# A change to a kernel

A Trainium2 kernel in raw Bass. Each change is traced through the code before it is run; then its result is given, and at the end why.

## The inputs

From the reference program:

~~~python
kernel_name = 'mk_flamingo_gated_d1_seqx_r8_e5e71d'
~~~

The reference program's inputs, by name, type and shape:

~~~text
x: float32 [32, 128, 128]
ctx_2048: float32 [32, 128, 256]
mask_BxS2_fk1: float32 [32, 128]
g_xattn: float32 [1]
g_ffn: float32 [1]
L0_xattn_W_src: float32 [256, 256]
L0_xattn_b_src: float32 [256]
L0_xattn_W_tgt: float32 [128, 128]
L0_xattn_b_tgt: float32 [128]
L0_xattn_W_out: float32 [128, 256]
L0_xattn_b_out: float32 [128]
L0_ffn_router_w: float32 [8, 128]
L0_ffn_w1: float32 [8, 128, 512]
L0_ffn_w2: float32 [8, 512, 128]
~~~

## The kernel

This version passes the check below. Parts that the changes do not touch are left out, as marked.

~~~python
from contextlib import ExitStack
import concourse.bass as bass
from concourse import mybir
F32 = mybir.dt.float32
BF16 = mybir.dt.bfloat16
U32 = mybir.dt.uint32
I32 = mybir.dt.int32
F32R = mybir.dt.float32r
ALU = mybir.AluOpType
ACT = mybir.ActivationFunctionType
AX = mybir.AxisListType
BATCH = 32
T = 128
D = 128
SRC = 256
FCH = SRC // 128
HEADS = 8
HD = D // HEADS
HALF = HEADS // 2
# ... lines 20 to 23 left out
GROUP = 4
GROUPS = BATCH // GROUP
EPS = 1e-5
# ... lines 27 to 39 stand in the diff
REGION = CAP + 128
PICKS = 2 * BATCH * T
RING = 8
XRING = 4
LAG_UP = 1
LAG_DOWN = 2
SLOTS = PICKS // 128 + EXPERTS - 1
# ... lines 47 to 61 stand in the diff
    n = GROUP * g + (k - lag)
    if isinstance(n, int) and not 0 <= n < BATCH:
        return None
    return n
def group(g, lag):
    n = g - lag
    if isinstance(n, int) and not 0 <= n < GROUPS:
        return None
    return n
def outbox(G):
    shared = GROUPS - LAG_ROUTE
    if not isinstance(G, int) or G <= shared:
# ... lines 74 to 89 left out
def wait(eng, sem, value):
    if not isinstance(value, int) or value > 0:
        eng.wait_ge(sem, value)
def gated_cross_attention_moe(nc, x, ctxT, mask, weights, vectors, w1, w2, ident_c, tables_c,
                              integers_c, rows, picked, out):
    with ExitStack() as stack:
        def sb(name, shape, dt=F32):
            return stack.enter_context(nc.sbuf_tensor(name, shape, dt))
        def bank(name, cols=512):
            return stack.enter_context(nc.psum_tensor(name, [128, cols], F32))
        def sem(name):
            return stack.enter_context(nc.semaphore(name))
        ident = sb("ident", [128, 128])
        tables = sb("tables", [128, HEADS + SLOTS + EXPERTS + 128 + EXPERTS * EXPERTS])
        headmask = tables[:, 0:HEADS]
# ... lines 105 to 112 left out
        ones_b = sb("ones_b", [128, 128], BF16)
# ... lines 114 to 121 left out
        bqry = wts[:, FCH * SRC + 3 * D + 129:FCH * SRC + 3 * D + 130]
# ... lines 123 to 126 left out
        wout_g = sb("wout_g", [128, 2, D])
        bout_g = sb("bout_g", [128, D])
        tgates = sb("tgates", [128, 2])
# ... lines 130 to 136 stand in the diff
        minus_half = sb("minus_half", [128, GROUP])
        xs = sb("xs", [128, BATCH, D])
# ... lines 139 to 152 stand in the diff
        onT = sb("onT", [128, GROUP, T])
        st1 = sb("st1", [128, GROUP, 6])
        mv1 = sb("mv1", [128, GROUP, 2])
# ... lines 156 to 180 left out
        before = sb("before", [128, EXPERTS], BF16)
# ... lines 182 to 203 left out
        w1c = sb("w1c", [128, 2, HID])
        yo = sb("yo", [128, RING, D])
        hid = probT[:, :, 0:HCH, :]
# ... lines 207 to 214 stand in the diff
        ps_tail = bank("ps_tail")
        ps_y = [ps_proj, ps_o]
        ps_x = [ps_xT, ps_tail]
        s_ident = sem("s_ident")
        s_wts = sem("s_wts")
        s_tables = sem("s_tables")
        s_ints = sem("s_ints")
        s_mask0 = sem("s_mask0")
        s_mask = sem("s_mask")
# ... lines 224 to 227 left out
        s_zero = sem("s_zero")
        s_pool0 = sem("s_pool0")
        s_gate = sem("s_gate")
        s_setup = sem("s_setup")
        s_ones = sem("s_ones")
# ... lines 233 to 239 stand in the diff
        s_ln1 = sem("s_ln1")
        s_rs1 = sem("s_rs1")
        s_mr1 = sem("s_mr1")
# ... lines 243 to 245 left out
        s_xnT = sem("s_xnT")
        s_proj = sem("s_proj")
        s_k = sem("s_k")
# ... lines 249 to 261 stand in the diff
        s_rsum = sem("s_rsum")
        s_on = sem("s_on")
        s_onTp = sem("s_onTp")
# ... lines 265 to 294 left out
        s_yb = [sem(f"s_yb{i}") for i in range(GROUPS)]
# ... lines 296 to 304 left out
        PAD_ROWS = 3
        x_v = x.rearrange("b t d -> t b d")
        out_v = out.rearrange("b t d -> t b d")
# ... lines 308 to 315 stand in the diff
            return ap.rearrange("p (h s) -> p h s", h=HALF)
        def seqs(ap):
            return ap.rearrange("p (b s) -> p b s", b=GROUP)
        def experts_of(engine, first, count):
            at = (slot_exp[0:1, first:first + count] if isinstance(first, int)
                  else slot_exp[0:1, bass.ds(first, count)])
            _, values = nc.values_load_multi_w_load_instructions(
                at, engines=[engine], min_val=0, max_val=EXPERTS - 1,
                skip_runtime_bounds_check_because="the plan takes the minimum with the last expert")
            return [bass.ds(v, 1) for v in values]
        block = stack.enter_context(nc.Block())
        @block.sync
        def _(sp):
            def row_of(at, highest):
                return nc.values_load(
                    at, engines=[mybir.EngineType.SP], min_val=0, max_val=highest,
                    skip_runtime_bounds_check_because="no expert has more than CAP rows, and no "
                    "slot past an expert's last one starts behind SPARE slots of zeros")
            sp.dma_start(xs[:, 0:GROUP, :], x_v[:, 0:GROUP, :]).then_inc(s_x, 16)
            sp.dma_start(ident[:, :], ident_c).then_inc(s_ident, 16)
            sp.dma_start(wts[:, :], weights).then_inc(s_wts, 16)
            sp.dma_start(vecs[:, :], vectors.broadcast_to([128, D + 2])).then_inc(s_wts, 16)
            for b in range(2):
# ... lines 339 to 356 stand in the diff
                    sp.dma_start(xs[:, bass.ds(GROUP * (g + 1), GROUP), :],
                                 x_v[:, bass.ds(GROUP * (g + 1), GROUP), :]).then_inc(s_x, 16)
                    wait(sp, s_mask, 16 * (g - 1))
                    sp.dma_start(maskbc[:, bass.ds(GROUP * T * (g + 1), GROUP * T)],
                                 mask_v[:, bass.ds(GROUP * T * (g + 1), GROUP * T)]
                                 .broadcast_to([128, GROUP * T])).then_inc(s_mask, 16)
                for b in range(GROUP):
                    sp.wait_ge(s_proj, GROUP * g + (b - GROUP + 1))
# ... lines 365 to 384 stand in the diff
            sp.wait_ge(s_pad0, 2)
            sp.dma_start(rows[EXPERTS * REGION:EXPERTS * REGION + 128 * SPARE, :]
                         .rearrange("(i p) c -> p i c", p=128),
                         padrow[:, :].unsqueeze(1).broadcast_to([128, SPARE, ROW])).then_inc(s_pads, 16)
            sp.wait_ge(s_plan, PAD_ROWS)
            for e in range(EXPERTS):
                r = row_of(pad_row[0:1, e:e + 1], EXPERTS * REGION - 128)
                sp.dma_start(rows[bass.ds(r, 128), :], padrow[:, :]).then_inc(s_pads, 16)
            sp.wait_ge(s_plan, PLAN)
            first = [row_of(slot_row[0:1, r:r + 1], (EXPERTS + 1) * REGION - 128) for r in range(RING)]
            sp.wait_ge(s_pads, 16 * (1 + EXPERTS))
            for i, used in (outbox(GROUPS - 2), outbox(GROUPS - 1)):
                sp.wait_ge(s_send[i], SEND * (used + 1))
            for r in range(RING):
                sp.dma_start(xg[:, r, :], rows[bass.ds(first[r], 128), :]).then_inc(f_load[r], 16)
            def load(j, r):
                at = row_of(slot_row[0:1, j:j + 1] if isinstance(j, int)
                            else slot_row[0:1, bass.ds(j, 1)], (EXPERTS + 1) * REGION - 128)
                sp.wait_ge(f_send[r], 2 * (j - r))
                sp.dma_start(xg[:, r, :], rows[bass.ds(at, 128), :]).then_inc(f_load[r], 16)
            with sp.Fori(1, SLOTS // RING) as q:
# ... lines 406 to 409 left out
            for r in range(RING):
                sp.wait_ge(f_send[r], 16 * len(range(r, SLOTS, RING)))
            for G in range(GROUPS):
                sp.dma_start(yb[G], picked_v[:, GROUP * G:GROUP * (G + 1), :, :]).then_inc(s_yb[G], 16)
            sp.wait_ge(s_out, 16 * GROUPS)
# ... lines 415 to 423 stand in the diff
                if k == 1 and G is not None:
                    pool.wait_ge(s_ln1, G + 1)
# ... lines 426 to 430 left out
                    nc.gpsimd.tensor_tensor(mr1[:, :], nm1[:, :], rs1[:, :], ALU.mult).then_inc(s_mr1, 1)
                G = group(g, LAG_OUT)
                if k == 2 and G is not None:
                    pool.wait_ge(s_ln2, G + 1)
                    wait(pool, s_x2n, GROUP * G)
                    nc.gpsimd.tensor_tensor(rs2[:, :], ve2[:, :], minus_half[:, :],
# ... lines 437 to 449 stand in the diff
                    pool.wait_ge(s_pos, POS * G + POS)
                    pool.wait_ge(s_rt, ROUTE * G + ROUTE)
                    pool.wait_ge(s_xr, 2 * G + 2)
                    settled()
                    for t in SENDS[k]:
                        pick, b = divmod(t, GROUP)
                        nc.gpsimd.indirect_dma_start(
                            out=rows, out_offset=bass.IndirectOffsetOnAxis(
                                ap=posi[:, i, pick, b:b + 1], axis=0),
                            in_=xr[:, i, pick, b, :], in_offset=None).then_inc(s_send[i], 16)
                G = group(g, 0)
                if k == 3 and G is not None:
                    if isinstance(g, int) and g == 0:
                        pool.wait_ge(s_setup, 3)
                        pool.wait_ge(s_tables, 32)
                    pool.wait_ge(s_xn, GROUP * G + GROUP)
                    nc.gpsimd.tensor_tensor(
                        xs[:, bass.ds(GROUP * G, GROUP), :], xs[:, bass.ds(GROUP * G, GROUP), :],
                        bout_g[:, :].unsqueeze(1).broadcast_to([128, GROUP, D]),
                        ALU.add).then_inc(s_xb, 1)
# ... lines 470 to 494 left out
        def _(act):
            act.wait_ge(s_wts, 32)
            nc.scalar.activation(tgates[:, :], gates, ACT.Tanh).then_inc(s_gate, 1)
            def normalise(G, seqs_of):
                for b in seqs_of:
                    nc.scalar.activation(
                        xn[:, b, :], xs[:, bass.ds(GROUP * G + b, 1), :].rearrange("p o d -> p (o d)"),
                        ACT.Identity, bias=mr1[:, b:b + 1], scale=rs1[:, b:b + 1]).then_inc(s_xn, 1)
            def step(g, k):
                n = sequence(g, k, LAG_PROJ)
                if n is not None:
                    act.wait_ge(s_xT, n + 1)
# ... lines 507 to 520 stand in the diff
                    wait(act, s_oproj, G)
                    nc.scalar.activation(flat(onT[:, :, :]), ps_tail[:, :], ACT.Copy).then_inc(s_onT, 1)
# ... lines 523 to 551 stand in the diff
                    wait(act, s_lg, G)
                    nc.scalar.activation(flat(x2nT[:, :, :]), ps_tail[:, :],
                                         ACT.Copy).then_inc(s_x2nT, 1)
                n = sequence(g, k, LAG_PV)
                if n is not None:
                    act.wait_ge(s_pv, n + 1)
                    wait(act, s_o, n)
                    nc.scalar.activation(flat(oT[:, :, :]), ps_o[:, 0:2 * T], ACT.Copy).then_inc(s_oT, 1)
                G = group(g, LAG_ROUTE)
                if k == 2 and G is not None:
                    act.wait_ge(s_rt, ROUTE * G + 2)
                    nc.scalar.activation(flat(lexp[:, :, :]), flat(lcen[:, :, :]),
                                         ACT.Exp).then_inc(s_lexp, 1)
                G = group(g, LAG_ROUTE)
                if k == 3 and G is not None:
                    box, used = outbox(G)
                    wait(act, s_send[box], SEND * used)
                    for i in range(2):
                        nc.scalar.activation(xr[:, box, i, :, 0:D], x2n[:, :, :],
                                             ACT.Copy).then_inc(s_xr, 1)
# ... lines 572 to 581 left out
            def work(q, r):
                j = slot_of(q, r, 0)
                if j is not None:
                    act.wait_ge(f_xT, j + 1)
                    wait(act, f_up, j - XRING + 1)
                    nc.scalar.activation(xt[:, r % XRING, :], ps_x[r % 2][:, 0:128],
                                         ACT.Copy).then_inc(f_xt, 1)
# ... lines 589 to 601 left out
        def _(dve):
# ... lines 603 to 607 left out
            def statistics(G, s, st, mv, ve, nm, done, used):
                wait(dve, used, GROUP * G)
                settled()
                for b in range(GROUP):
                    nc.vector.bn_stats(st[:, b, :], xs[:, bass.ds(GROUP * G + b, 1), :]
# ... lines 613 to 618 left out
                nc.vector.tensor_scalar(nm[:, :], mv[:, :, 0], -1.0, None, ALU.mult).then_inc(done[0], 1)
                nc.vector.tensor_scalar(ve[:, :], mv[:, :, 1], EPS, None, ALU.add).then_inc(done[1], 1)
            def early_setup():
                dve.wait_ge(s_gate, 1)
                nc.vector.tensor_scalar(flat(wout_g[:, :, :]), wout, tgates[:, 0:1], None,
# ... lines 624 to 650 stand in the diff
                def then(ins):
                    at[0] += 1
# ... lines 653 to 655 left out
                def per_expert(ap):
                    return ap.unsqueeze(2).broadcast_to([128, GROUP, EXPERTS])
                def first():
                    logits = seqs(ps_tail[:, :])[:, :, 0:EXPERTS]
                    dve.wait_ge(s_lg, G + 1)
                    then(nc.vector.tensor_reduce(lmax[:, :], logits, AX.X, ALU.max))
                    done(1)
                    then(nc.vector.tensor_tensor(lcen[:, :, :], logits, per_expert(lmax[:, :]),
                                                 ALU.subtract))
# ... lines 665 to 706 left out
            def label(G):
                box, used = outbox(G)
                wait(dve, s_send[box], SEND * used)
                nc.vector.tensor_copy(
                    xr[:, box, :, :, D + 1].bitcast(I32),
                    dest[:, bass.ds(GROUP * G, GROUP), :].rearrange("p b k -> p k b")).then_inc(s_rt, 1)
                dve.wait_ge(s_rt, ROUTE * G + 21)
                nc.vector.tensor_tensor(
                    xr[:, box, :, :, D].rearrange("p k b -> p b k"), topp[:, :, :],
                    tw[:, :].unsqueeze(2).broadcast_to([128, GROUP, 2]), ALU.mult).then_inc(s_rt, 1)
                dve.wait_ge(s_rt, ROUTE * G + ROUTE)
            def place_picks(G):
                dve.wait_ge(s_rank, G + 1)
                nc.vector.tensor_tensor(
                    place[:, :, :], ps_tail[:, 0:GROUP * EXPERTS].rearrange("p (b e) -> p b e", b=GROUP),
                    regions[:, :].unsqueeze(1).broadcast_to([128, GROUP, EXPERTS]),
                    ALU.add).then_inc(s_pos, 1)
            def position(G):
                dve.wait_ge(s_pos, POS * G + 1)
                nc.vector.tensor_tensor(
                    placed[:, :, :, :], sel[:, :, :, :],
                    place[:, :, :].unsqueeze(1).broadcast_to([128, 2, GROUP, EXPERTS]),
                    ALU.mult).then_inc(s_pos, 1)
                nc.vector.tensor_tensor(before[:, :], before[:, :], picks[:, :], ALU.add).then_inc(s_pos, 1)
                dve.wait_ge(s_pos, POS * G + 2)
                nc.vector.tensor_reduce(pos[:, :, :], placed[:, :, :, :], AX.X, ALU.add).then_inc(s_pos, 1)
# ... lines 733 to 736 left out
            def plan():
                at = [0]
                def then(ins):
                    at[0] += 1
                    ins.then_inc(s_plan, 1)
                    dve.wait_ge(s_plan, at[0])
# ... lines 743 to 755 left out
                then(nc.vector.tensor_tensor(
                    past[:, :, :], iota[:, 0:SLOTS].unsqueeze(2).broadcast_to([128, SLOTS, EXPERTS]),
                    ends[:, :].unsqueeze(1).broadcast_to([128, SLOTS, EXPERTS]), ALU.is_ge))
                then(nc.vector.tensor_tensor(
                    gone[:, :, :], past[:, :, :],
                    nslots[:, :].unsqueeze(1).broadcast_to([128, SLOTS, EXPERTS]), ALU.mult))
                then(nc.vector.tensor_reduce(sexp[:, :], past[:, :, :], AX.X, ALU.add))
                then(nc.vector.tensor_reduce(sgone[:, :], gone[:, :, :], AX.X, ALU.add))
                then(nc.vector.tensor_tensor(srow[:, :], iota[:, 0:SLOTS], sgone[:, :], ALU.subtract))
                then(nc.vector.tensor_scalar(sgone[:, :], srow[:, :], 128.0, None, ALU.mult))
                then(nc.vector.scalar_tensor_tensor(slot_row[:, :], sexp[:, :], float(REGION),
                                                    sgone[:, :], ALU.mult, ALU.add))
                then(nc.vector.tensor_scalar(slot_exp[:, :], sexp[:, :], float(EXPERTS - 1), None,
                                             ALU.min))
                assert at[0] == PLAN
            parts = []
# ... lines 772 to 784 stand in the diff
                    o3 = ps_o[:, 0:2 * T].rearrange("p (h c) -> p h c", c=VPAD)
                    dve.wait_ge(s_o, n + 1)
# ... lines 787 to 790 left out
                    nc.vector.tensor_tensor(
                        on[:, (k - LAG_O) % GROUP, :].rearrange("p (h c) -> p h c", c=HD),
                        o3[:, :, 0:HD], rsum[:, r, :].unsqueeze(2).broadcast_to([128, HEADS, HD]),
# ... lines 794 to 830 stand in the diff
                G = group(g, LAG_ROUTE)
                if k == 3 and G is not None:
# ... lines 833 to 835 left out
                G = group(g, LAG_OUT)
                if k == 3 and G is not None:
# ... lines 838 to 841 left out
                    for b in range(GROUP):
                        nc.vector.tensor_scalar(
                            x2n[:, b, :],
                            xs[:, bass.ds(GROUP * G + b, 1), :].rearrange("p o d -> p (o d)"),
                            nm2[:, b:b + 1], rs2[:, b:b + 1], ALU.add, ALU.mult).then_inc(s_x2n, 1)
# ... lines 847 to 851 left out
                if k == 1 and G is not None:
# ... lines 853 to 855 left out
                    nc.vector.tensor_tensor(x4, seqs(ps_tail[:, :]), x4, ALU.add).then_inc(s_x2, 1)
# ... lines 857 to 870 left out
            def work(q, r):
                j = slot_of(q, r, 0)
                if r == 0 and j is not None:
                    first = RING * q
# ... lines 875 to 882 left out
                if j is not None:
# ... lines 884 to 886 left out
                    nc.vector.tensor_scalar(yo[:, i, :], ps_y[i % 2][:, 0:D], xg[:, i, D:D + 1], None,
                                            ALU.mult).then_inc(f_y, 1)
            each_slot(dve, work)
            for G in range(GROUPS):
                x4 = xs[:, GROUP * G:GROUP * (G + 1), :]
                dve.wait_ge(s_yb[G], 16)
                nc.vector.tensor_tensor(x4, x4, yb[G][:, :, 0, :], ALU.add).then_inc(s_y1, 1)
                dve.wait_ge(s_y1, G + 1)
                nc.vector.tensor_tensor(x4, x4, yb[G][:, :, 1, :], ALU.add).then_inc(s_y2, 1)
        @block.tensor
        def _(pe):
            pe.wait_ge(s_setup, 1)
# ... lines 899 to 904 stand in the diff
                    pe.wait_ge(s_xn, n + 1)
# ... lines 906 to 924 stand in the diff
                    wait(pe, s_pos, POS * (G - 2) + 1)
                    for b in range(GROUP):
                        last = nc.tensor.transpose(ps_tail[:, b * T:(b + 1) * T], on[:, b, :], ident[:, :])
                    last.then_inc(s_onTp, 1)
                n = sequence(g, k, LAG_O)
                if n is not None:
                    pe.wait_ge(s_oT, n + 1)
# ... lines 932 to 947 stand in the diff
                    b = (k - LAG_PROJ) % GROUP
                    pe.wait_ge(s_xnT, n + 1)
                    pe.wait_ge(s_ctx[b], 16 * g)
                    wait(pe, s_xo, n)
                    for c in range(FCH):
                        nc.tensor.matmul(ps_proj[:, 0:T], wsrc[:, c, 0:D], ctxs[:, b, c, :],
                                         start=(c == 0), stop=(c == FCH - 1))
                    nc.tensor.matmul(ps_proj[:, T:2 * T], wtgt, xnT[:, r, :], start=True, stop=True)
                    for c in range(FCH):
                        nc.tensor.matmul(ps_proj[:, 2 * T:3 * T], ctxs[:, b, c, :], wsrc[:, c, D:2 * D],
                                         start=(c == 0), stop=(c == FCH - 1))
                    nc.tensor.matmul(ps_proj[:, 3 * T:4 * T], xnT[:, r, :], wout_g[:, 0, :],
                                     start=True, stop=True).then_inc(s_proj, 1)
                G = group(g, LAG_ROUTE)
                if k == 0 and G is not None:
                    pe.wait_ge(s_x2n, GROUP * G + GROUP)
                    pe.wait_ge(s_onT, min(G + 2, GROUPS) if isinstance(G, int) else G + 2)
                    wait(pe, s_pos, POS * (G - 1) + 1)
                    for b in range(GROUP):
                        last = nc.tensor.transpose(ps_tail[:, b * T:(b + 1) * T], x2n[:, b, :], ident[:, :])
                    last.then_inc(s_x2Tp, 1)
                G = group(g, LAG_OUT)
                if k == 1 and G is not None:
                    pe.wait_ge(s_onT, G + 1)
                    wait(pe, s_x2nT, G)
                    for b in range(GROUP):
                        last = nc.tensor.matmul(ps_tail[:, b * D:(b + 1) * D], onT[:, b, :],
                                                wout_g[:, 1, :], start=True, stop=True)
                    last.then_inc(s_oproj, 1)
                G = group(g, LAG_ROUTE)
                if k == 2 and G is not None:
                    pe.wait_ge(s_x2nT, G + 1)
                    wait(pe, s_x2, min(G + 2, GROUPS) if isinstance(G, int) else G + 2)
                    wait(pe, s_pos, POS * (G - 1) + 1)
                    for b in range(GROUP):
                        last = nc.tensor.matmul(ps_tail[:, b * 128:(b + 1) * 128], x2nT[:, b, :],
                                                router, start=True, stop=True)
                    last.then_inc(s_lg, 1)
                n = sequence(g, k, LAG_PV)
                if n is not None:
# ... lines 988 to 994 stand in the diff
                        q = h % HALF
                        last = nc.tensor.matmul(
                            ps_o[VPAD * q:VPAD * (q + 1), (h // HALF) * T:(h // HALF + 1) * T],
                            vals[:, (k - LAG_PV) % 4, h, :], probT[:, r, h, :], start=True, stop=True)
                    last.then_inc(s_pv, 1)
                G = group(g, LAG_ROUTE)
# ... lines 1001 to 1007 stand in the diff
                        left = GROUP - 1 - b
                        nc.tensor.matmul(
                            ps_tail[:, EXPERTS * (b + 1):EXPERTS * GROUP], ones_b[:, :],
                            sel_b[:, b, :].unsqueeze(1).broadcast_to([128, left, EXPERTS]),
                            start=False, stop=False)
                    nc.tensor.matmul(ps_tail[:, 0:GROUP * EXPERTS], ones_b[:, :],
                                     before[:, :].unsqueeze(1).broadcast_to([128, GROUP, EXPERTS]),
                                     start=False, stop=True).then_inc(s_rank, 1)
            each_step(pe, step)
            pe.wait_ge(s_pos, POS * GROUPS)
            nc.tensor.matmul(ps_tail[:, 0:EXPERTS], ones_b[:, :], before[:, :], start=True,
# ... lines 1019 to 1022 left out
            def work(q, r):
                if r == 0:
                    first = RING * q - LAG_DOWN if not isinstance(q, int) or q > 0 else 0
# ... lines 1026 to 1033 left out
                if j is not None:
                    pe.wait_ge(f_load[r], 2 * (j - r) + 16)
                    wait(pe, f_xt, j - 1)
                    nc.tensor.transpose(ps_x[r % 2][:, 0:128], xg[:, r, 0:D], ident[:, :]).then_inc(f_xT, 1)
                j = slot_of(q, r, LAG_UP)
                if j is not None:
# ... lines 1040 to 1043 left out
                    for c in range(HCH):
                        last = nc.tensor.matmul(
# ... lines 1046 to 1048 left out
                    last.then_inc(f_up, 1)
                j = slot_of(q, r, LAG_DOWN)
                if j is not None:
# ... lines 1052 to 1055 left out
                    for c in range(HCH):
                        last = nc.tensor.matmul(ps_y[i][:, 0:D], hid[:, i, c, :],
                                                w2s[:, e, c, :].rearrange("p o d -> p (o d)"),
                                                start=(c == 0), stop=(c == HCH - 1))
                    last.then_inc(f_down, 1)
# ... lines 1061 to 1101 left out
~~~

## The check

Each version is built for the chip and then run in the instruction-level simulator with its race detector on. The run must end, and the outputs must be finite and agree with the reference within bounds. A version can fail by a data race, a semaphore race, a deadlock, NaN or inf, wrong values, a read of memory that it has not written, or a refusal by the build. The simulator fills memory that was never written with NaN and refuses most reads of bytes that still belong to an earlier tile. The race detector takes semaphore waits and drains, with what follows from them, as order. Queue order serves between TensorE's matmuls and transposes, except in the row-tile case below; on another engine it does not order a compute instruction's write after an earlier compute instruction's read, whatever the distance. It also counts as data races, when nothing orders them, two engines on one PSUM bank and 32-partition quadrant, reads included; two matmuls from different row tiles of one tiling mode into one bank and quadrant; and two Pool instructions in which different Q7 cores both read or both write the same 16 partitions, the cores being counted from each operand's start partition. A wait on an engine's compute instruction covers its earlier compute instructions. Most reads of SBUF or PSUM bytes last written under another tensor's name are refused, padding included.

## Change 1, to the kernel above

~~~diff
--- before.py
+++ after.py
@@ -27,13 +27,13 @@
 SCALE = float(HD) ** -0.5
 MASKED = 1e30
 LAG_PROJ = 4
-LAG_SCORE = 6
+LAG_SCORE = 5
+LAG_ST = 6
 LAG_PV = 7
 LAG_O = 8
 LAG_OUT = 3
 LAG_ROUTE = 4
 LAG_SEND = 5
-STEADY = LAG_SEND
 DRAINED = GROUPS + LAG_SEND
 ROW = D + 2
 CAP = BATCH * T
@@ -47,15 +47,9 @@
 SPARE = SLOTS - PICKS // 128
 NOWHERE = 1 << 20
 SENDS = (range(0, 3), range(3, 6), range(6, 8), range(0))
-LATE_MAX = (2,)
+KQ = 4
 def each_step(eng, body):
-    for g in range(STEADY):
-        for k in range(GROUP):
-            body(g, k)
-    with eng.Fori(STEADY, GROUPS) as g:
-        for k in range(GROUP):
-            body(g, k)
-    for g in range(GROUPS, DRAINED):
+    for g in range(DRAINED):
         for k in range(GROUP):
             body(g, k)
 def sequence(g, k, lag):
@@ -130,7 +124,11 @@
         w1s = sb("w1s", [128, EXPERTS, HID])
         w2s = sb("w2s", [128, EXPERTS, HCH, D])
         maskbc = sb("maskbc", [128, BATCH * T])
-        maskrow = sb("maskrow", [1, BATCH * T])
+        maskn = sb("maskn", [BATCH, T])
+        pen = sb("pen", [128, BATCH * T], BF16)
+        pencol = sb("pencol", [128, BATCH])
+        parity = sb("parity", [128, 2])
+        negident = sb("negident", [128, 128], F32R)
         scratch = sb("scratch", [128, 32])
         pscratch = sb("pscratch", [128, 32])
         ascratch = sb("ascratch", [128, 2])
@@ -139,14 +137,13 @@
         ctxs = sb("ctxs", [128, GROUP, FCH, T])
         xn = sb("xn", [128, GROUP, D])
         xnT = sb("xnT", [128, 2, T])
-        kT = sb("kT", [128, 2, T])
-        qT = sb("qT", [128, 2, 2, T])
-        kblk = sb("kblk", [128, 2, HEADS, T])
+        kT = sb("kT", [128, KQ, T])
+        qT = sb("qT", [128, KQ, T])
+        keo = sb("keo", [128, KQ, 2, T])
+        qeo = sb("qeo", [128, KQ, 2, T])
         vals = sb("vals", [128, 4, HEADS, VPAD])
-        prob = sb("prob", [128, 2, HEADS, T])
         probT = sb("probT", [128, 2, HEADS, T])
-        rowmax = sb("rowmax", [128, 2, HEADS])
-        nmax = sb("nmax", [128, 2, HALF])
+        rowmax = sb("rowmax", [128, KQ, HEADS], F32R)
         oT = sb("oT", [128, 2, T])
         rsum = sb("rsum", [128, 2, HEADS])
         on = sb("on", [128, GROUP, D])
@@ -207,8 +204,8 @@
         yb = [half.rearrange("p (g b k d) -> p g b k d", b=GROUP, k=2, d=D)[:, g]
               for half in (w1s[:, :, :].rearrange("p e h -> p (e h)"), maskbc[:, :])
               for g in range(GROUPS // 2)]
-        ps_score = [bank("ps_score0"), bank("ps_score1")]
-        ps_pT = [bank("ps_pT0"), bank("ps_pT1")]
+        ps_pair = bank("ps_pair", 4 * 512).rearrange("p (i c) -> p i c", i=4)
+        ps_score = [ps_pair[:, 0, :], ps_pair[:, 1, :]]
         ps_xT = bank("ps_xT")
         ps_proj = bank("ps_proj")
         ps_o = bank("ps_o")
@@ -233,7 +230,8 @@
         s_bias = sem("s_bias")
         s_pad0 = sem("s_pad0")
         s_pen = sem("s_pen")
-        s_penal = [sem(f"s_penal{i}") for i in range(2)]
+        s_maskT = sem("s_maskT")
+        s_pencol = sem("s_pencol")
         s_late = sem("s_late")
         s_st1 = sem("s_st1")
         s_nm1 = sem("s_nm1")
@@ -249,13 +247,12 @@
         s_q = sem("s_q")
         s_v = sem("s_v")
         s_xo = sem("s_xo")
-        s_kb = sem("s_kb")
+        s_keo = sem("s_keo")
+        s_qeo = sem("s_qeo")
         s_sc = sem("s_sc")
         s_max = sem("s_max")
-        s_cen = sem("s_cen")
+        s_st = sem("s_st")
         s_exp = sem("s_exp")
-        s_pT = sem("s_pT")
-        s_pTs = sem("s_pTs")
         s_pv = sem("s_pv")
         s_oT = sem("s_oT")
         s_o = sem("s_o")
@@ -308,8 +305,7 @@
         picked_v = picked.rearrange("(b t k) d -> t b k d", t=T, k=2)
         mask_v = mask.rearrange("b t -> (b t)").unsqueeze(0)
         M0 = 2 * GROUP * T
-        ROWS = (slice(0, 64), slice(64, 128))
-        OTHER = (64, 0)
+        PAIRS = [slice(32 * i, 32 * i + 32) for i in range(HEADS // 2)]
         def flat(ap):
             return ap.rearrange("p a b -> p (a b)")
         def heads(ap):
@@ -339,18 +335,12 @@
                 sp.dma_start(ctxs[:, b, :, :], ctxT[:, b, :, :]).then_inc(s_ctx[b], 16)
             sp.dma_start(maskbc[:, 0:M0], mask_v[:, 0:M0].broadcast_to([128, M0])).then_inc(s_mask0, 16)
             sp.dma_start(tables[:, :], tables_c).then_inc(s_tables, 16)
-            sp.dma_start(maskrow[:, :], mask_v).then_inc(s_tables, 16)
+            sp.dma_start(maskn[:, :], mask).then_inc(s_tables, 16)
             for b in range(2, GROUP):
                 sp.dma_start(ctxs[:, b, :, :], ctxT[:, b, :, :]).then_inc(s_ctx[b], 16)
             sp.wait_ge(s_x, 16)
             sp.dma_start(xs[:, GROUP:2 * GROUP, :], x_v[:, GROUP:2 * GROUP, :]).then_inc(s_x, 16)
             sp.dma_start(integers[:, :], integers_c).then_inc(s_ints, 16)
-            def penalise(n, r):
-                sp.wait_ge(s_kb, n + 1)
-                for h in range(2):
-                    sp.dma_start(kblk[OTHER[h]:OTHER[h] + 1, r, HALF * h:HALF * (h + 1), :],
-                                 maskrow[:, bass.ds(T * n, T)].unsqueeze(1).broadcast_to([1, HALF, T])
-                                 ).then_inc(s_penal[r], 16)
             def loads(g, more=True, experts=False):
                 if more:
                     sp.wait_ge(s_x, 16 * (g + 1))
@@ -365,20 +355,16 @@
                     sp.dma_start(ctxs[:, b, :, :],
                                  ctxT[:, bass.ds(GROUP * g + b, 1), :, :]
                                  .rearrange("p o c t -> p (o c) t")).then_inc(s_ctx[b], 16)
-                    penalise(GROUP * (g - 1) + b, b % 2)
                     if experts:
                         e = EXPERTS // GROUP * b
                         sp.dma_start(w1s[:, e:e + EXPERTS // GROUP, :],
                                      w1[e:e + EXPERTS // GROUP, :, :].rearrange("e d h -> d e h")
                                      ).then_inc(s_w1, 16)
-            sp.wait_ge(s_pen, 1)
             loads(1)
             loads(2, experts=True)
             with sp.Fori(3, GROUPS - 1) as g:
                 loads(g)
             loads(GROUPS - 1, more=False)
-            for b in range(GROUP):
-                penalise(GROUP * (GROUPS - 1) + b, b % 2)
             for e in range(EXPERTS):
                 sp.dma_start(w2s[:, e, :, :], w2[e, :, :].rearrange("(c p) d -> p c d", p=128)
                              ).then_inc(s_ffnw, 16)
@@ -415,9 +401,8 @@
         @block.gpsimd
         def _(pool):
             nc.gpsimd.memset(minus_half[:, :], -0.5).then_inc(s_zero, 1)
-            nc.gpsimd.memset(qT[:, :, :, :], 0.0).then_inc(s_zero, 1)
             nc.gpsimd.memset(vals[:, :, :, :], 0.0).then_inc(s_zero, 1)
-            pool.wait_ge(s_zero, 3)
+            pool.wait_ge(s_zero, 2)
             nc.gpsimd.memset(vals[:, :, :, HD:HD + 1], 1.0).then_inc(s_pool0, 1)
             def step(g, k):
                 G = group(g, 0)
@@ -437,13 +422,27 @@
                                             ALU.pow).then_inc(s_rs2, 1)
                 n = sequence(g, k, LAG_PROJ)
                 if n is not None:
-                    r = (k - LAG_PROJ) % 2
+                    r = (k - LAG_PROJ) % KQ
+                    if isinstance(n, int) and n == 0:
+                        pool.wait_ge(s_late, 2)
                     pool.wait_ge(s_k, n + 1)
-                    wait(pool, s_sc, 2 * (n - 1))
+                    wait(pool, s_sc, n - 3)
                     nc.gpsimd.tensor_tensor(
-                        kblk[:, r, :, :], kT[:, r, :].unsqueeze(1).broadcast_to([128, HEADS, T]),
-                        headmask.unsqueeze(2).broadcast_to([128, HEADS, T]),
-                        ALU.mult).then_inc(s_kb, 1)
+                        keo[:, r, :, :], kT[:, r, :].unsqueeze(1).broadcast_to([128, 2, T]),
+                        parity[:, :].unsqueeze(2).broadcast_to([128, 2, T]), ALU.mult).then_inc(s_keo, 1)
+                    pool.wait_ge(s_q, n + 1)
+                    wait(pool, s_st, n - 3)
+                    nc.gpsimd.tensor_tensor(
+                        qeo[:, r, :, :], qT[:, r, :].unsqueeze(1).broadcast_to([128, 2, T]),
+                        parity[:, :].unsqueeze(2).broadcast_to([128, 2, T]), ALU.mult).then_inc(s_qeo, 1)
+                G = group(g, 1)
+                if k == 0 and G is not None:
+                    if isinstance(G, int) and G == 0:
+                        pool.wait_ge(s_mask0, 16)
+                    wait(pool, s_mask, 16 * (G - 1))
+                    cols = bass.ds(GROUP * T * G, GROUP * T)
+                    nc.gpsimd.tensor_scalar(pen[:, cols], maskbc[:, cols], -1.0, MASKED,
+                                            ALU.add, ALU.mult).then_inc(s_pen, 1)
                 G = group(g, LAG_SEND)
                 if SENDS[k] and G is not None:
                     i = outbox(G)[0]
@@ -507,14 +506,17 @@
                     wait(act, s_proj, n - 1)
                     nc.scalar.activation(xnT[:, (k - LAG_PROJ) % 2, :], ps_xT[:, 0:T],
                                          ACT.Copy).then_inc(s_xnT, 1)
-                n = sequence(g, k, LAG_PV)
-                if n is not None:
-                    r = (k - LAG_PV) % 2
+                n = sequence(g, k, LAG_ST)
+                if n is not None:
+                    r = (k - LAG_ST) % 2
+                    if isinstance(n, int) and n == 0:
+                        act.wait_ge(s_pencol, 1)
+                    act.wait_ge(s_st, n + 1)
                     wait(act, s_pv, n - 1)
-                    for h in range(2):
-                        act.wait_ge(s_pT, 2 * n + (h + 1))
-                        nc.scalar.activation(flat(probT[:, r, HALF * h:HALF * (h + 1), :]),
-                                             ps_pT[h][:, :], ACT.Copy).then_inc(s_pTs, 1)
+                    nc.scalar.activation(
+                        probT[:, r, :, :].rearrange("p (i a) t -> p i (a t)", a=2),
+                        ps_pair[:, :, r * 256:(r + 1) * 256], ACT.Exp, scale=SCALE,
+                        bias=pencol[:, bass.ds(n, 1)]).then_inc(s_exp, 1)
                 G = group(g, LAG_OUT)
                 if k == 0 and G is not None:
                     act.wait_ge(s_onTp, G + 1)
@@ -523,29 +525,14 @@
                 n = sequence(g, k, LAG_PROJ)
                 if n is not None:
                     act.wait_ge(s_proj, n + 1)
-                    wait(act, s_kb, n - 1)
-                    nc.scalar.activation(kT[:, (k - LAG_PROJ) % 2, :], ps_proj[:, 0:T], ACT.Identity,
+                    wait(act, s_st, n - 3)
+                    nc.scalar.activation(kT[:, (k - LAG_PROJ) % KQ, :], ps_proj[:, 0:T], ACT.Identity,
                                          bias=bkey).then_inc(s_k, 1)
                     wait(act, s_pv, n - 3)
                     nc.scalar.activation(
                         vals[:, (k - LAG_PROJ) % 4, :, 0:HD],
                         ps_proj[:, 2 * T:3 * T].rearrange("p (h c) -> p h c", c=HD),
                         ACT.Copy).then_inc(s_v, 1)
-                n = sequence(g, k, LAG_SCORE)
-                if n is not None:
-                    r = (k - LAG_SCORE) % 2
-                    for h in range(2):
-                        act.wait_ge(s_cen, 2 * n + (h + 1))
-                        p = prob[:, r, HALF * h:HALF * (h + 1), :]
-                        if h == 1 and k in LATE_MAX:
-                            wait(act, s_pT, 2 * (n - 1))
-                            for j in range(HALF):
-                                last = nc.scalar.activation(
-                                    p[:, j, :], ps_score[1][:, j * T:(j + 1) * T], ACT.Exp,
-                                    scale=SCALE, bias=nmax[:, r, j:j + 1])
-                        else:
-                            last = nc.scalar.activation(flat(p), flat(p), ACT.Exp, scale=SCALE)
-                        last.then_inc(s_exp, 1)
                 G = group(g, LAG_ROUTE)
                 if k == 0 and G is not None:
                     act.wait_ge(s_x2Tp, G + 1)
@@ -624,27 +611,29 @@
                                         ALU.mult).then_inc(s_setup, 1)
                 nc.vector.tensor_scalar(bout_g[:, :], bout, tgates[:, 0:1], None,
                                         ALU.mult).then_inc(s_setup, 1)
-                dve.wait_ge(s_zero, 3)
-                nc.vector.memset(qT[OTHER[0]:OTHER[0] + 1, :, 0, :], 1.0).then_inc(s_ones, 1)
-                nc.vector.memset(qT[OTHER[1]:OTHER[1] + 1, :, 1, :], 1.0).then_inc(s_ones, 1)
+                dve.wait_ge(s_tables, 32)
+                dve.wait_ge(s_ident, 16)
+                nc.vector.memset(ones_b[:, :], 1.0).then_inc(s_ones, 1)
+                nc.vector.tensor_reduce(parity[:, :], headmask.rearrange("p (i a) -> p a i", a=2), AX.X,
+                                        ALU.add).then_inc(s_late, 1)
+                nc.vector.tensor_scalar(negident[:, :], ident[:, :], -1.0, None, ALU.mult).then_inc(s_late, 1)
+                dve.wait_ge(s_maskT, 1)
+                nc.vector.tensor_scalar(pencol[:, :], ps_tail[:, D:D + BATCH], -1.0, MASKED,
+                                        ALU.add, ALU.mult).then_inc(s_pencol, 1)
                 dve.wait_ge(s_bias, 1)
                 dve.wait_ge(s_setup, 2)
                 nc.vector.tensor_tensor(bout_g[:, :], bout_g[:, :], ps_tail[:, 0:D],
                                         ALU.add).then_inc(s_setup, 1)
-                dve.wait_ge(s_tables, 32)
-                nc.vector.tensor_scalar(maskrow[:, :], maskrow[:, :], -1.0, MASKED,
-                                        ALU.add, ALU.mult).then_inc(s_pen, 1)
             def late_setup():
                 nc.vector.memset(padrow[:, 0:D], 0.0).then_inc(s_pad0, 1)
                 nc.vector.memset(before[:, :], 0.0).then_inc(s_late, 1)
-                nc.vector.memset(ones_b[:, :], 1.0).then_inc(s_late, 1)
                 nc.vector.memset(rsum[:, :, :], 1.0).then_inc(s_late, 1)
                 dve.wait_ge(s_tables, 32)
                 dve.wait_ge(s_ints, 16)
                 nc.vector.tensor_copy(padrow[:, D:ROW].bitcast(I32), padmeta).then_inc(s_pad0, 1)
                 nc.vector.tensor_copy(strict_b[:, :], strict).then_inc(s_late, 1)
                 nc.vector.tensor_scalar(regions[:, :], iota8, float(REGION), None, ALU.mult).then_inc(s_late, 1)
-                dve.wait_ge(s_late, 5)
+                dve.wait_ge(s_late, 6)
                 settled()
             def routing(G):
                 at = [0]
@@ -772,13 +761,13 @@
             def step(g, k):
                 n = sequence(g, k, LAG_SCORE)
                 if n is not None:
-                    r = (k - LAG_SCORE) % 2
-                    wait(dve, s_cen, 2 * (n - 1))
-                    for h in range(2):
-                        dve.wait_ge(s_sc, 2 * n + (h + 1))
-                        nc.vector.tensor_reduce(rowmax[:, r, HALF * h:HALF * (h + 1)],
-                                                heads(ps_score[h][:, :]), AX.X, ALU.max
-                                                ).then_inc(s_max, 1)
+                    i = (k - LAG_SCORE) % 2
+                    dve.wait_ge(s_sc, n + 1)
+                    wait(dve, s_st, n - 3)
+                    nc.vector.tensor_reduce(
+                        rowmax[:, (k - LAG_SCORE) % KQ, :],
+                        ps_pair[:, :, i * 256:(i + 1) * 256].rearrange("p i (a s) -> p i a s", a=2), AX.X,
+                        ALU.max).then_inc(s_max, 1)
                 n = sequence(g, k, LAG_O)
                 if n is not None:
                     r = (k - LAG_O) % 2
@@ -794,37 +783,20 @@
                         ALU.mult).then_inc(s_on, 1)
                 if k == 3 and group(g, LAG_ROUTE) is not None:
                     parts[1]()
-                n = sequence(g, k, LAG_SCORE)
-                if n is not None:
-                    r = (k - LAG_SCORE) % 2
-                    wait(dve, s_pT, 2 * (n - 1))
-                    for h in range(2):
-                        dve.wait_ge(s_max, 2 * n + (h + 1))
-                        if h == 1 and k in LATE_MAX:
-                            wait(dve, s_exp, 2 * (n - 1))
-                            nc.vector.tensor_scalar(nmax[:, r, :], rowmax[:, r, HALF:HEADS], -SCALE,
-                                                    None, ALU.mult).then_inc(s_cen, 1)
-                        else:
-                            nc.vector.tensor_tensor(
-                                prob[:, r, HALF * h:HALF * (h + 1), :], heads(ps_score[h][:, :]),
-                                rowmax[:, r, HALF * h:HALF * (h + 1)].unsqueeze(2)
-                                .broadcast_to([128, HALF, T]), ALU.subtract).then_inc(s_cen, 1)
                 if k == 3 and group(g, LAG_ROUTE) is not None:
                     parts[2]()
                 n = sequence(g, k, LAG_PROJ)
                 if n is not None:
-                    r = (k - LAG_PROJ) % 2
                     cols = bass.ds(n * T, T)
                     if isinstance(n, int) and n == 0:
                         dve.wait_ge(s_mask0, 16)
                     if k == 0:
                         wait(dve, s_mask, 16 * (g - 2))
                     dve.wait_ge(s_v, n + 1)
-                    wait(dve, s_sc, 2 * (n - 1))
-                    for h, rows_of in enumerate(ROWS):
-                        nc.vector.scalar_tensor_tensor(
-                            qT[rows_of, r, h, :], ps_proj[rows_of, T:2 * T], bqry[rows_of, :],
-                            maskbc[rows_of, cols], ALU.add, ALU.mult).then_inc(s_q, 1)
+                    wait(dve, s_st, n - 3)
+                    nc.vector.scalar_tensor_tensor(
+                        qT[:, (k - LAG_PROJ) % KQ, :], ps_proj[:, T:2 * T], bqry, maskbc[:, cols],
+                        ALU.add, ALU.mult).then_inc(s_q, 1)
                     dve.wait_ge(s_xb, g)
                     x1 = xs[:, bass.ds(n, 1), :].rearrange("p o d -> p (o d)")
                     nc.vector.tensor_tensor(x1, ps_proj[:, 3 * T:4 * T], x1, ALU.add).then_inc(s_xo, 1)
@@ -899,6 +871,9 @@
             nc.tensor.matmul(ps_tail[:, 0:D], bval.broadcast_to([128, 128]), wout_g[:, 1, :],
                              start=True, stop=True).then_inc(s_bias, 1)
             pe.wait_ge(s_ident, 16)
+            pe.wait_ge(s_tables, 32)
+            nc.tensor.transpose(ps_tail[:, D:D + BATCH], maskn[:, :], ident[0:BATCH, 0:BATCH]
+                                ).then_inc(s_maskT, 1)
             def step(g, k):
                 n = sequence(g, k, LAG_PROJ)
                 if n is not None:
@@ -906,19 +881,40 @@
                     wait(pe, s_xnT, n)
                     nc.tensor.transpose(ps_xT[:, 0:T], xn[:, (k - LAG_PROJ) % GROUP, :],
                                         ident[:, :]).then_inc(s_xT, 1)
+                n = sequence(g, k, LAG_ST)
+                if n is not None:
+                    r = (k - LAG_ST) % KQ
+                    half = (k - LAG_ST) % 2 * 256
+                    pe.wait_ge(s_max, n + 1)
+                    pe.wait_ge(s_qeo, n + 1)
+                    for i, rows_of in enumerate(PAIRS):
+                        nc.tensor.matmul(ps_pair[:, i, half:half + 256], kT[rows_of, r, :],
+                                         qeo[rows_of, r, :, :], start=True, stop=False)
+                    for h in range(HEADS):
+                        at = half + h % 2 * T
+                        last = nc.tensor.matmul(ps_pair[:, h // 2, at:at + T],
+                                                rowmax[:, r, h:h + 1].broadcast_to([128, 128]),
+                                                negident[:, :], start=False, stop=h % 2 == 1)
+                    last.then_inc(s_st, 1)
                 n = sequence(g, k, LAG_SCORE)
                 if n is not None:
-                    r = (k - LAG_SCORE) % 2
+                    r = (k - LAG_SCORE) % KQ
+                    half = (k - LAG_SCORE) % 2 * 256
+                    pe.wait_ge(s_keo, n + 1)
+                    pe.wait_ge(s_q, n + 1)
                     if isinstance(n, int) and n == 0:
-                        pe.wait_ge(s_ones, 2)
-                    pe.wait_ge(s_q, 2 * n + 2)
-                    pe.wait_ge(s_penal[r], 16 * (n - r) + 32)
-                    for h in range(2):
-                        wait(pe, s_exp if h == 1 and (k - 1) % GROUP in LATE_MAX else s_cen,
-                             2 * n + (h - 1))
-                        nc.tensor.matmul(ps_score[h][:, :], qT[:, r, h, :],
-                                         flat(kblk[:, r, HALF * h:HALF * (h + 1), :]),
-                                         start=True, stop=True).then_inc(s_sc, 1)
+                        pe.wait_ge(s_ones, 1)
+                    wait(pe, s_pen, g - (LAG_SCORE - k + GROUP - 1) // GROUP + 1)
+                    wait(pe, s_exp, n - 1)
+                    for i, rows_of in enumerate(PAIRS):
+                        nc.tensor.matmul(ps_pair[:, i, half:half + 256], qT[rows_of, r, :],
+                                         keo[rows_of, r, :, :], start=True, stop=False)
+                    for i in range(len(PAIRS)):
+                        last = nc.tensor.matmul(
+                            ps_pair[:, i, half:half + 256], ones_b[32 * i:32 * i + 1, :],
+                            pen[32 * i:32 * i + 1, bass.ds(n * T, T)].unsqueeze(1).broadcast_to([1, 2, T]),
+                            start=False, stop=True)
+                    last.then_inc(s_sc, 1)
                 G = group(g, LAG_OUT)
                 if k == 0 and G is not None:
                     pe.wait_ge(s_on, GROUP * G + GROUP)
@@ -932,16 +928,6 @@
                     for h in range(2):
                         last = nc.tensor.transpose(ps_o[:, h * T:(h + 1) * T], oT[:, h, :], ident[:, :])
                     last.then_inc(s_o, 1)
-                n = sequence(g, k, LAG_PV)
-                if n is not None:
-                    r = (k - LAG_PV) % 2
-                    for h in range(2):
-                        pe.wait_ge(s_exp, 2 * n + (h + 1))
-                        wait(pe, s_pTs, 2 * n + (h - 1))
-                        for j in range(HALF):
-                            last = nc.tensor.transpose(ps_pT[h][:, j * T:(j + 1) * T],
-                                                       prob[:, r, HALF * h + j, :], ident[:, :])
-                        last.then_inc(s_pT, 1)
                 n = sequence(g, k, LAG_PROJ)
                 if n is not None:
                     r = (k - LAG_PROJ) % 2
@@ -988,7 +974,7 @@
                     r = (k - LAG_PV) % 2
                     if isinstance(n, int) and n == 0:
                         pe.wait_ge(s_pool0, 1)
-                    pe.wait_ge(s_pTs, 2 * n + 2)
+                    pe.wait_ge(s_exp, n + 1)
                     pe.wait_ge(s_v, n + 1)
                     wait(pe, s_on, n)
                     for h in range(HEADS):
@@ -1001,7 +987,7 @@
                 if k == 3 and G is not None:
                     pe.wait_ge(s_rt, ROUTE * G + SELECTED)
                     if isinstance(G, int) and G == 0:
-                        pe.wait_ge(s_late, 5)
+                        pe.wait_ge(s_late, 6)
                     nc.tensor.matmul(ps_tail[:, 0:GROUP * EXPERTS], strict_b[:, :], flat(sel_b[:, :, :]),
                                      start=True, stop=False)
                     for b in range(GROUP - 1):
~~~

### Trace

1. The diff, hunk by hunk:
 - Constants: LAG_SCORE 6→5, LAG_ST=6 and KQ=4 are new, STEADY and LATE_MAX go, and each_step is fully unrolled.
 - SBUF: maskrow, kblk, prob and nmax go. maskn, pen (BF16), pencol, parity, negident (F32R), keo and qeo arrive. kT, qT and rowmax get four slots.
 - PSUM: ps_score0/1 and ps_pT0/1 become ps_pair, four banks, each cut into two 256-column halves.
 - Semaphores: s_penal, s_kb, s_cen, s_pT and s_pTs go. s_maskT, s_pencol, s_keo, s_qeo and s_st arrive.
 - SP: penalise and its wait on s_pen go, and maskn is loaded.
 - Pool: the qT memset goes. keo, qeo and pen are computed.
 - ACT: one Exp from ps_pair into probT replaces the copies and the old Exps.
 - DVE: setup of ones_b, parity, negident and pencol. One max per sequence, no centring, one qT product.
 - PE: mask transpose, LAG_ST block, new score block, pT transposes removed, PV waits on s_exp, s_late 5→6.

2. Space. The removed or shrunk buffers cost per partition maskrow 16 KiB, kblk 8 KiB, prob 8 KiB. The additions are pen 8 KiB, keo and qeo 4 KiB each, and a few small ones. SBUF shrinks. PSUM: ps_pair 4, plus ps_xT, ps_proj, ps_o and ps_tail, makes 8 banks, which fits exactly.

3. Setup counts. The s_late increments are parity, negident, before, rsum, strict_b, regions: 6, which matches `dve.wait_ge(s_late, 6)`. Pool waits for 2, and the first two increments in DVE order are parity and negident. s_zero now has two visible increments and a wait for 2. s_tables gets 32 from tables and maskn. pencol reads ps_tail[:, D:D+32] after `dve.wait_ge(s_maskT, 1)`. The PE transpose that writes it follows the bias matmul, and no DVE access to ps_tail precedes that wait in the printed lines. These agree.

4. Operands of the ST block. Does the rowmax matmul subtract properly? lhsT is rowmax[k,h] broadcast over m, and rhs is -identity, so the output [m, t] is -rowmax[t,h]. The preceding matmul gives k·q with the key on partitions and the query on columns, so the maximum belongs to the query column. That is right. pencol[s, n] as the Exp bias is the mask penalty by key partition, unscaled, which is harmless at 1e30. Both rowmax and negident are F32R. rowmax is [128, 8] while the reduced input is [128, 4, 2]; the element counts match, and no printed line shows whether the builder minds the shape.

5. Accumulation bits. The score matmul for pair i uses row tile 32*i into bank i with start=True on 256 columns. The penalty matmul uses ones_b[32*i], the same row tile and the same bank. The ST matmuls do likewise, and the rowmax matmuls have K=128, which is another tiling mode. start=True clears the bits of the whole bank, as the Trainium skill's page "PSUM — Partial Sum Buffer" states, but data in the other half stays, and that half's group is already complete since each block finishes before the next on PE. Numbers survive.

6. The s_pen arithmetic. For k=1, g=1, n=0: (5-1+3)//4 = 1, so the wait is for 1. For k=0, g=2, n=3: (5+3)//4 = 2, again 1, and group 0 is right. For k=1, g=7, n=24: wait 7, group 6. Pool issues pen for G=0 at g=1, k=0, after work that depends only on projections 0. No cycle shows.

7. Ring reuse. kT slot n%4 is rewritten after `wait(act, s_st, n - 3)`, that is, ST of n-4 done. qT likewise, and scores n-4 precede ST n-4 on PE. keo waits s_sc n-3, qeo s_st n-3, and rowmax s_st n-3. For n=4 each asks for 1, issued at global steps 5 and 6, before step 8. The order of every engine permits progress, so deadlock is not seen. Last trip, n=31: ST at step 37, well inside DRAINED steps.

8. Banks of ps_pair: who is there at once? Halves share all four banks and all four quadrants, so any unordered pair of engines collides even on disjoint columns. First PE against the DVE max. Score 1 (step 6) comes after ST 0 on PE, and ST 0 has `pe.wait_ge(s_max, n + 1)` = 1. So the max of 0 is complete before ST 0 and score 1. That pair is ordered.

9. Now PE against the ACT Exp. At step 6 PE issues ST 0, with s_st becoming 1, then score 1. Exp 0 waits `act.wait_ge(s_st, n + 1)` = 1 and reads `ps_pair[:, :, 0:256]`, four banks on 128 partitions. Score 1 has `wait(pe, s_exp, n - 1)` = wait for 0, which the helper skips. Its other waits are s_keo ≥ 2, s_q ≥ 2, s_ones and s_pen. Can any imply Exp 0? keo 1 depends on s_k 2 and s_late; kT 1 depends on s_proj 2, and its s_st wait is negative, hence skipped. q 1 depends on s_v 2, and vals 1 waits s_pv on -2, skipped. Could ACT queue order help? kT 1 belongs to step 5 while Exp 0 is issued in step 6, so kT 1 comes before it. Nothing orders Exp 0 before score 1's writes to columns 256:512 of the same banks.

10. A middle trip, n=10. Score 10 waits s_exp ≥ 9, so Exps 0 to 8 are done. Exp 9 is released by s_st = 10, the instruction directly in front of score 10 on PE. keo 10 and q 10 come from step 14 on Pool and DVE, with ACT feeding kT 10 and vals 10 in step 14. Exp 9 is in step 15, after them. So the pair is unordered again, each trip. The half-based guard protects bytes (the n-2 tenant of the half) but not the bank.

11. Other pairs. The DVE max of 10 waits s_sc ≥ 11 and s_st ≥ 7, with Exp 9 unordered: ACT and DVE both read the same banks. ST 10 likewise waits only s_max 11 and s_qeo 11, not Exp 9. These are the same fault from other sides. The same Trainium skill page says that any two engines on one bank and quadrant at the same time raise a collision, reads included and disjoint columns too, and tells authors to guard by bank and quadrant.

12. Weighing. Arithmetic, counts, rings and masks appear sound. A build refusal from the reduce shape or dtype mixing remains a small possibility. The unordered Exp n-1 against score n holds on every schedule, from n=1, and is counted by the race detector as a data race. The forecast is a PSUM bank conflict between ACT's Exp on one half of ps_pair and PE's score matmuls on the other half.

Verdict before the run: it fails with a data race (chance of passing: 6 in 100).

### Result

The version failed with a data race.

~~~text
PsumBankConflict: PSUM bank conflict (core 0): Activation READ(ps_pair) and the earlier PE WRITE(ps_pair) both use PSUM bank 0, partitions 0-31, and nothing orders them: the earlier instruction is PE instruction #42 and engine Activation is only synchronized with PE instructions through #37.
Prior Instruction I-3661 :  PE Matmult out=[dt.float32@ps_pair_set+256:[[2048, 128], [1, 256]]] in=[dt.bfloat16@pen_set+128:[[4096, 1], [0, 2], [1, 128]], dt.bfloat16@ones_b_set:[[128, 1], [1, 128]]] start_tensor_calc=False stop_tensor_calc=True tile_size=(32, 128) tile_position=(0, 0) 
Current Instruction I-1252 : ACT Activation wait:S[s_st]>=1 out=[dt.float32@probT_set:[[2048, 128], [1, 1024]]] in=[dt.float32@ps_pair_set:[[2048, 128], [512, 4], [1, 256]], dt.float32@pencol_set:[[32, 128], [1, 1]], 0.25, 0] func=ActivationFunctionType.Exp  update:S[s_exp]++1
~~~

## Trying a fix

Step 9 found it: PE #42, score 1's penalty matmul on ps_pair bank 0, is unordered with Exp 0, which is synchronised only through #37. Score n needs Exp n-1 finished; waiting there also orders max n and ST n, the sides step 11 named.

~~~diff
--- before.py
+++ after.py
@@ -906,5 +906,5 @@
                         pe.wait_ge(s_ones, 1)
                     wait(pe, s_pen, g - (LAG_SCORE - k + GROUP - 1) // GROUP + 1)
-                    wait(pe, s_exp, n - 1)
+                    wait(pe, s_exp, n)
                     for i, rows_of in enumerate(PAIRS):
                         nc.tensor.matmul(ps_pair[:, i, half:half + 256], qT[rows_of, r, :],
~~~

Score n now follows Exp n-1; max n follows through s_sc, and ST n through s_max, so every engine pair on ps_pair is ordered. The new risk is deadlock: PE waits for an Exp of the same step. That Exp needs ST n-1, already issued ahead of the wait, and older PV work, so a cycle is unlikely unless a left-out wait closes one. Numerical or later bank faults hidden by the early stop remain possible. Chance of passing: 82 in 100.

The patched version passed the check.

The pass confirms that the one wait removes the conflict and closes no deadlock; the patched version was not run on a chip. The patch cures the fault. It gives up the overlap of Exp n-1 with score n, and with max n and ST n behind it, so the two column halves no longer let the engines work side by side. A wait at ST n alone would leave score n open.

## Why change 1 failed

The check decides the case: two engines on one bank and 32-partition quadrant need an order, whatever the columns. The Trainium skill's page "PSUM — Partial Sum Buffer" says the same of a chip. Before the change, `ps_score` and `ps_pT` were separate banks, and s_cen, s_exp and s_pTs guarded their reuse. By that page a chip is harmed when the accesses overlap in time: PSUM_COLLISION, status 1004, and mostly wrong data for a colliding read.

The trace in hindsight. Steps 9 and 10 decided it, and their finding holds: the guard is skipped at n=1, and at n=10 it leaves Exp 9 open. One detail of step 9 is false: it lists s_ones among score 1's waits, but `pe.wait_ge(s_ones, 1)` stands under `n == 0` and belongs to score 0. It comes earlier on PE and does not order Exp 0, so the finding stands. Two side remarks are also inexact. Step 6 says that the Pool work ahead of the first `pen` depends only on projection 0, but it also waits on `s_setup`, `s_tables`, `s_xn` and `s_late`. Step 7 sets step 37 against "DRAINED steps", but DRAINED counts 13 groups of four, which is 52 steps. Neither changes the forecast. The doubts of steps 4 and 12 about the reduce shape and F32R operands are settled: the failing version was built and ran as far as the conflict, and the patched version passed. Step 11's other pairs are closed by the same wait: max 10 follows score 10 through s_sc, and ST 10 follows max 10 through s_max, so both follow Exp 9. The waits that steps 9 and 10 name are all printed. The message shows the pair at n=1; for n=10 the finding also takes it that no left-out line on Pool or DVE adds an order. Step 3's order of the s_late increments also needs the calls of `early_setup` and `late_setup`, which are left out.

To carry over. When a change double-buffers inside a PSUM bank by columns, check each engine's access against the other half's current user as well as the same half's last tenant. A guard reaching back two trips protects the bytes but leaves the bank shared with the previous trip's reader.
